# Load-completion waits of the Vector and Tensor engines in the mixture-of-experts kernel (`experts_kernel`)

A Trainium2 kernel in raw Bass, reviewed for correctness before it was run.

## The reference

~~~python
import numpy as np
import jax
import jax.numpy as jnp
def _softmax(x, axis=-1):
    return jax.nn.softmax(x, axis=axis)
def _gelu(x):
    return jax.nn.gelu(x, approximate=True)
def _silu(x):
    return jax.nn.silu(x)
def _sigmoid(x):
    return jax.nn.sigmoid(x)
def _layernorm(x, axis=-1, eps=1e-05):
    m = jnp.mean(x, axis=axis, keepdims=True)
    v = jnp.var(x, axis=axis, keepdims=True)
    return (x - m) / jnp.sqrt(v + eps)
def _scatter_add(tgt, idx, src, axis=0):
    return tgt.at[idx].add(src)
def _segment_sum(src, seg, n):
    return jax.ops.segment_sum(src, seg, n)
kernel_name = 'mk_sandwich_d1_jaxref_r4_f92bd9'
def setup_inputs(seed: int=0):
    np.random.seed(seed)
    _w = jnp.asarray
    def _L0_attn_setup():
        import jax, jax.numpy as jnp
        import numpy as np
        EPS = float(np.finfo(np.float32).eps)
        B, S, F_, E, H = (8, 1024, 256, 256, 16)
        HD = E // H
        LAYER = 1
        LAMBDA_INIT = 0.8 - 0.6 * float(np.exp(-0.3 * (LAYER - 1)))
        SCALE = 1.0 / float(np.sqrt(E // 2))
        def _rms(x, g):
            return x * jax.lax.rsqrt(jnp.mean(x * x, axis=-1, keepdims=True) + EPS) * g
        key = jax.random.key(seed)
        ks = jax.random.split(key, 7)
        x = jax.random.normal(ks[0], (B, S, F_), jnp.float32)
        s = 0.02
        Wq = jax.random.normal(ks[1], (E, F_), jnp.float32) * s
        Wk = jax.random.normal(ks[2], (E, F_), jnp.float32) * s
        Wv = jax.random.normal(ks[3], (E, F_), jnp.float32) * s
        W1 = jax.random.normal(ks[4], (E, E), jnp.float32) * s
        W2 = jax.random.normal(ks[5], (E, E), jnp.float32) * s
        lambda_params = jnp.full((4,), 0.8, jnp.float32)
        g1 = jnp.ones((F_,), jnp.float32)
        g2 = jnp.ones((HD,), jnp.float32)
        g3 = jnp.ones((E,), jnp.float32)
        return dict(x=x, Wq=Wq, Wk=Wk, Wv=Wv, lambda_params=lambda_params, g1=g1, g2=g2, g3=g3, W1=W1, W2=W2)
    _L0_attn_in = _L0_attn_setup()
    def _L0_ffn_setup():
        import jax, jax.numpy as jnp
        import numpy as np
        B, S, D = (2, 512, 256)
        H, HKV = (16, 4)
        HD = D // H
        F, E, K = (512, 8, 2)
        THETA = 10000.0
        EPS = 1e-05
        def _rmsnorm(x, w):
            return x * jax.lax.rsqrt(jnp.mean(x * x, axis=-1, keepdims=True) + EPS) * w
        def _rope_cos_sin(seq_len, head_dim, theta):
            inv_freq = 1.0 / theta ** (jnp.arange(0, head_dim, 2, dtype=jnp.float32) / head_dim)
            freqs = jnp.arange(seq_len, dtype=jnp.float32)[:, None] * inv_freq
            return (jnp.cos(freqs), jnp.sin(freqs))
        def _apply_rope(x, cos, sin):
            x1, x2 = jnp.split(x, 2, axis=-1)
            c = cos[None, :, None, :]
            s = sin[None, :, None, :]
            return jnp.concatenate([x1 * c - x2 * s, x2 * c + x1 * s], axis=-1)
        key = jax.random.key(seed)
        ks = jax.random.split(key, 12)
        s = 0.02
        return {'hidden_states': jax.random.normal(ks[0], (B, S, D), jnp.float32), 'ln1_w': 1.0 + 0.1 * jax.random.normal(ks[1], (D,), jnp.float32), 'ln2_w': 1.0 + 0.1 * jax.random.normal(ks[2], (D,), jnp.float32), 'Wq': s * jax.random.normal(ks[3], (D, H * HD), jnp.float32), 'Wk': s * jax.random.normal(ks[4], (D, HKV * HD), jnp.float32), 'Wv': s * jax.random.normal(ks[5], (D, HKV * HD), jnp.float32), 'Wo': s * jax.random.normal(ks[6], (H * HD, D), jnp.float32), 'Wr': s * jax.random.normal(ks[7], (D, E), jnp.float32), 'Wg': s * jax.random.normal(ks[8], (E, D, F), jnp.float32), 'Wu': s * jax.random.normal(ks[9], (E, D, F), jnp.float32), 'Wd': s * jax.random.normal(ks[10], (E, F, D), jnp.float32)}
    _L0_ffn_in = _L0_ffn_setup()
    _d = {'L0_attn_x': _L0_attn_in['x'], 'L0_attn_Wq': _L0_attn_in['Wq'], 'L0_attn_Wk': _L0_attn_in['Wk'], 'L0_attn_Wv': _L0_attn_in['Wv'], 'L0_attn_lambda_params': _L0_attn_in['lambda_params'], 'L0_attn_g1': _L0_attn_in['g1'], 'L0_attn_g2': _L0_attn_in['g2'], 'L0_attn_g3': _L0_attn_in['g3'], 'L0_attn_W1': _L0_attn_in['W1'], 'L0_attn_W2': _L0_attn_in['W2'], 'L0_ffn_ln1_w': _L0_ffn_in['ln1_w'], 'L0_ffn_ln2_w': _L0_ffn_in['ln2_w'], 'L0_ffn_Wq': _L0_ffn_in['Wq'], 'L0_ffn_Wk': _L0_ffn_in['Wk'], 'L0_ffn_Wv': _L0_ffn_in['Wv'], 'L0_ffn_Wo': _L0_ffn_in['Wo'], 'L0_ffn_Wr': _L0_ffn_in['Wr'], 'L0_ffn_Wg': _L0_ffn_in['Wg'], 'L0_ffn_Wu': _L0_ffn_in['Wu'], 'L0_ffn_Wd': _L0_ffn_in['Wd']}
    _x0 = _d['L0_attn_x']
    _d['L0_attn_x'] = jax.random.normal(jax.random.fold_in(jax.random.key(seed), 1), (8, 1024, 256), dtype=_x0.dtype)
    del _x0
    return _d
def reference(L0_attn_x, L0_attn_Wq, L0_attn_Wk, L0_attn_Wv, L0_attn_lambda_params, L0_attn_g1, L0_attn_g2, L0_attn_g3, L0_attn_W1, L0_attn_W2, L0_ffn_ln1_w, L0_ffn_ln2_w, L0_ffn_Wq, L0_ffn_Wk, L0_ffn_Wv, L0_ffn_Wo, L0_ffn_Wr, L0_ffn_Wg, L0_ffn_Wu, L0_ffn_Wd):
    def _L0_attn_ref(x, Wq, Wk, Wv, lambda_params, g1, g2, g3, W1, W2):
        import jax, jax.numpy as jnp
        import numpy as np
        EPS = float(np.finfo(np.float32).eps)
        B, S, F_, E, H = (8, 1024, 256, 256, 16)
        HD = E // H
        LAYER = 1
        LAMBDA_INIT = 0.8 - 0.6 * float(np.exp(-0.3 * (LAYER - 1)))
        SCALE = 1.0 / float(np.sqrt(E // 2))
        def _rms(x, g):
            return x * jax.lax.rsqrt(jnp.mean(x * x, axis=-1, keepdims=True) + EPS) * g
        b, s_len, _ = x.shape
        xn = _rms(x, g1)
        Q = jnp.einsum('bsf,ef->bse', xn, Wq).reshape(b, s_len, H, HD)
        K = jnp.einsum('bsf,ef->bse', xn, Wk).reshape(b, s_len, H, HD)
        V = jnp.einsum('bsf,ef->bse', xn, Wv).reshape(b, s_len, H, HD)
        pQ = jax.nn.elu(Q)
        pK = jax.nn.elu(K)
        Q1, Q2 = jnp.split(pQ, 2, axis=-1)
        K1, K2 = jnp.split(pK, 2, axis=-1)
        kv1 = jnp.einsum('bshe,bshd->bsed', K1, V) * SCALE
        kv2 = jnp.einsum('bshe,bshd->bsed', K2, V) * SCALE
        w1 = jnp.einsum('bshe,bsed->bshd', Q1, kv1)
        w2 = jnp.einsum('bshe,bsed->bshd', Q2, kv2)
        lmb = jnp.exp(lambda_params[0] * lambda_params[1]) - jnp.exp(lambda_params[2] * lambda_params[3]) + LAMBDA_INIT
        attn = w1 - lmb * w2
        attn = (1.0 - LAMBDA_INIT) * _rms(attn, g2)
        attn = attn.reshape(b, s_len, E)
        attn = _rms(attn, g3) + attn
        h = jax.nn.gelu(jnp.einsum('bse,fe->bsf', attn, W1), approximate=False)
        out = jnp.einsum('bsf,ef->bse', h, W2) + attn
        return out
    def _L0_ffn_ref(hidden_states, ln1_w, ln2_w, Wq, Wk, Wv, Wo, Wr, Wg, Wu, Wd):
        import jax, jax.numpy as jnp
        import numpy as np
        B, S, D = (2, 512, 256)
        H, HKV = (16, 4)
        HD = D // H
        F, E, K = (512, 8, 2)
        THETA = 10000.0
        EPS = 1e-05
        def _rmsnorm(x, w):
            return x * jax.lax.rsqrt(jnp.mean(x * x, axis=-1, keepdims=True) + EPS) * w
        def _rope_cos_sin(seq_len, head_dim, theta):
            inv_freq = 1.0 / theta ** (jnp.arange(0, head_dim, 2, dtype=jnp.float32) / head_dim)
            freqs = jnp.arange(seq_len, dtype=jnp.float32)[:, None] * inv_freq
            return (jnp.cos(freqs), jnp.sin(freqs))
        def _apply_rope(x, cos, sin):
            x1, x2 = jnp.split(x, 2, axis=-1)
            c = cos[None, :, None, :]
            s = sin[None, :, None, :]
            return jnp.concatenate([x1 * c - x2 * s, x2 * c + x1 * s], axis=-1)
        b, s, d = hidden_states.shape
        residual = hidden_states
        h = _rmsnorm(hidden_states, ln1_w)
        q = (h @ Wq).reshape(b, s, H, HD)
        k = (h @ Wk).reshape(b, s, HKV, HD)
        v = (h @ Wv).reshape(b, s, HKV, HD)
        cos, sin = _rope_cos_sin(s, HD, THETA)
        q = _apply_rope(q, cos, sin)
        k = _apply_rope(k, cos, sin)
        rep = H // HKV
        k = jnp.repeat(k, rep, axis=2)
        v = jnp.repeat(v, rep, axis=2)
        scores = jnp.einsum('bqhd,bkhd->bhqk', q, k) / np.sqrt(HD).astype(np.float32)
        causal = jnp.tril(jnp.ones((s, s), dtype=bool))
        scores = jnp.where(causal[None, None], scores, jnp.finfo(scores.dtype).min)
        attn = jax.nn.softmax(scores, axis=-1)
        ctx = jnp.einsum('bhqk,bkhd->bqhd', attn, v).reshape(b, s, H * HD)
        attn_out = ctx @ Wo
        h = jnp.clip(residual + attn_out, -100.0, 100.0)
        residual = h
        hn = _rmsnorm(h, ln2_w)
        flat = hn.reshape(b * s, d)
        logits = flat @ Wr
        probs = jax.nn.softmax(logits, axis=-1)
        topv, topi = jax.lax.top_k(probs, K)
        topv = topv / jnp.sum(topv, axis=-1, keepdims=True)
        w = jnp.sum(jax.nn.one_hot(topi, E, dtype=flat.dtype) * topv[..., None], axis=1)
        g = jnp.einsum('td,edf->etf', flat, Wg)
        u = jnp.einsum('td,edf->etf', flat, Wu)
        a = jax.nn.silu(g) * u
        o = jnp.einsum('etf,efd->etd', a, Wd)
        moe_out = jnp.einsum('te,etd->td', w, o).reshape(b, s, d)
        out = jnp.clip(residual + moe_out, -100.0, 100.0)
        return out
    x = L0_attn_x
    x = x + _layernorm(_L0_attn_ref(_layernorm(x, axis=-1), L0_attn_Wq, L0_attn_Wk, L0_attn_Wv, L0_attn_lambda_params, L0_attn_g1, L0_attn_g2, L0_attn_g3, L0_attn_W1, L0_attn_W2), axis=-1)
    x = x + _layernorm(_L0_ffn_ref(_layernorm(x, axis=-1), L0_ffn_ln1_w, L0_ffn_ln2_w, L0_ffn_Wq, L0_ffn_Wk, L0_ffn_Wv, L0_ffn_Wo, L0_ffn_Wr, L0_ffn_Wg, L0_ffn_Wu, L0_ffn_Wd), axis=-1)
    return x
_drawn_inputs = setup_inputs
def setup_inputs(seed=0):
    import zlib
    import numpy as np
    out = dict(_drawn_inputs(seed))
    spreads = {'L0_attn_lambda_params': (0.800000011920929, 0.2),
     'L0_attn_g1': (1.0, 0.2),
     'L0_attn_g2': (1.0, 0.2),
     'L0_attn_g3': (1.0, 0.2)}
    factors = {'L0_ffn_ln1_w': 8.0,
     'L0_ffn_ln2_w': 8.0,
     'L0_ffn_Wq': 8.0,
     'L0_ffn_Wk': 8.0,
     'L0_ffn_Wv': 8.0,
     'L0_ffn_Wo': 8.0,
     'L0_ffn_Wr': 8.0,
     'L0_ffn_Wg': 8.0,
     'L0_ffn_Wu': 8.0,
     'L0_ffn_Wd': 7.996}
    for name, (base, spread) in spreads.items():
        noise = np.random.default_rng([zlib.crc32(name.encode()), seed]).standard_normal(out[name].shape)
        drawn = base * np.exp(spread * noise) if base else spread * noise
        out[name] = jnp.asarray(drawn.astype(out[name].dtype))
    for name, factor in factors.items():
        out[name] = (out[name] * factor).astype(out[name].dtype)
    return out
~~~

## The kernel before

This version deadlocked:

~~~text
DeadlockException: Deadlock detected!
simulate(): machine quiescent with 52 timeline(s) still parked — deadlock:
  core 0 I-3953: parked on SemWait { wait: SyncWait { sync_type: semaphore, id: 209, ant_name: Some("m_y"), wait_mode: sem_ge_imm, wait_value: Some(2), wait_reg: None }, receive_overhead_ns: 0 }
  core 0 I-3995: parked on SemWait { wait: SyncWait { sync_type: semaphore, id: 205, ant_name: Some("m_yvar"), wait_mode: sem_ge_imm, wait_value: Some(2), wait_reg: None }, receive_overhead_ns: 35 }
  core 0 I-3997: parked on DeviceAcquire { device: Engine { engine: Pool, component: WAIT_STAGE }, role: OTHER, parts: DeviceParts { mask: 65535, mode: 0 } }
  core 0 I-3999: parked on DeviceAcquire { device: Engine { engine: Pool, component: WAIT_STAGE }, role: OTHER, parts: DeviceParts { mask: 65535, mode: 0 } }
  core 0 I-4001: parked on DeviceAcquire { device: Engine { engine: Pool, component: WAIT_STAGE }, role: OTHER, parts: DeviceParts { mask: 65535, mode: 0 } }
  core 0 I-4003: parked on DeviceAcquire { device: Engine { engine: Pool, component: WAIT_STAGE }, role: OTHER, parts: DeviceParts { mask: 65535, mode: 0 } }
  core 0 I-4005: parked on DeviceAcquire { device: Engine { engine: Pool, component: WAIT_STAGE }, role: OTHER, parts: DeviceParts { mask: 65535, mode: 0 } }
  core 0 I-4007: parked on DeviceAcquire { device: Engine { engine: Pool, component: WAIT_STAGE }, role: OTHER, parts: DeviceParts { mask: 65535, mode: 0 } }
[cut]
~~~

Parts that the change does not touch are left out, as marked.

~~~python
from contextlib import ExitStack
import numpy as np
import concourse.bass as bass
from concourse import mybir
F32 = mybir.dt.float32
BF16 = mybir.dt.bfloat16
U32 = mybir.dt.uint32
ALU = mybir.AluOpType
ACT = mybir.ActivationFunctionType
AX = mybir.AxisListType
P = 128
B, S, D = 8, 1024, 256
NT = S // P
FC = D // P
H, HD = 16, 16
HKV = 4
G = H // HKV
KV = HKV * HD
NQKV = D + 2 * KV
E, F = 8, 512
FK = F // P
CH = 4
LN_EPS = 1e-5
EPS1 = float(np.finfo(np.float32).eps)
LAMBDA_INIT = 0.8 - 0.6 * float(np.exp(-0.3 * 0))
SCALE1 = 1.0 / float(np.sqrt(D // 2))
SCALE2 = 0.25
THETA = 10000.0
MASKED = -1e30
Q_PART = [0, 0, 0, 1, 1, 2]
K_PART = [0, 1, 2, 0, 1, 0]
NSLOT = len(Q_PART)
MROW = NSLOT * HD
KROWS = MROW + 3
# ... lines 35 to 43 left out
class Signals:
    def __init__(self, nc, ctx, names, prefix):
        self.all = []
        self.table = {}
        for name in names.split():
            s = Signal(ctx.enter_context(nc.semaphore(prefix + name)))
# ... lines 50 to 53 left out
def attention_kernel(nc, a, dram):
    ctx = ExitStack()
    with ctx:
        def sb(name, shape, dt=F32):
            return ctx.enter_context(nc.sbuf_tensor(name, shape, dt))
        def ps(name, shape, dt=F32):
            return ctx.enter_context(nc.psum_tensor(name, shape, dt))
# ... lines 61 to 81 left out
        X = sb("X", [P, NT, D])
        AT = sb("AT", [P, NT, D])
        A2 = sb("A2", [P, NT, D])
        O1 = sb("O1", [P, NT, D])
        HS = sb("HS", [P, NT, D])
        XN = sb("XN", [P, 2, D])
        XT = sb("XT", [P, 2, FC, P])
        EX = sb("EX", [P, 2, 2 * D])
        QK = sb("QK", [P, 2, 2 * D])
        VS = sb("VS", [P, 2, D])
        KP = sb("KP", [P, 2, D])
        KVS = sb("KVS", [P, D])
        SQ = sb("SQ", [P, 2, D])
# ... lines 95 to 98 left out
        QST = workb[:, 0:H * S].rearrange("p (h s) -> p h s", h=H)
        QTS = workb[:, H * S:H * S + 3 * FC * S].rearrange("p (j c s) -> p j c s", j=3, c=FC)
        KST = sb("KST", [P, HKV, S], BF16)
        KTS = sb("KTS", [KV, 3, S], BF16)
        A2T = sb("A2T", [P, FC, CH * P])
        HT = sb("HT", [P, 2, FC, CH * P])
        Q2 = sb("Q2", [P, 2, D + KV])
        RA = sb("RA", [P, D + KV])
        RB = sb("RB", [P, D + KV])
        PT = sb("PT", [P, 2, 3, D + KV], BF16)
        V1 = sb("V1", [P, NT, HKV, 32])
        PR = sb("PR", [P, 8, 512])
        OT = sb("OT", [P, 512])
        RC = sb("RC", [P, 4, G])
        NM = sb("NM", [P, NT, G])
        NMR = sb("NMR", [P, NT, G])
        MT = sb("MT", [P, NT, 3, G], BF16)
        MR = sb("MR", [3 * G, S], BF16)
        CTX = O1
        H2 = A2
        FL = AT
# ... lines 120 to 122 left out
        MS = sb("MS", [P, NT, H])
        R16 = sb("R16", [P, NT, H])
        LG = sb("LG", [P, NT, E])
# ... lines 126 to 130 left out
        MX = ps("MX", [P, 2, 2, 512])
        SP_ = ps("SP_", [P, 2, 512])
        OA = ps("OA", [P, 512])
        OB = ps("OB", [P, 512])
# ... lines 135 to 140 left out
        arrive = ctx.enter_context(nc.semaphore("batch_arrive"))
        go = {n: ctx.enter_context(nc.semaphore("batch_go_" + n)) for n in ("act", "dve", "pe", "pool")}
# ... lines 143 to 145 left out
        NWLOAD = 5 + 3 + 1 + 1 + 2 + 3 + 1 + 1
        phases = 5
        STEPS = 3 * CH
        PPS = -(-G * NT // STEPS)
# ... lines 150 to 242 left out
        def _(pool):
# ... lines 244 to 287 left out
            with pool.Fori(0, B) as b:
# ... lines 289 to 303 left out
                R = R16[:, :, :].rearrange("p t h -> p (t h)")
# ... lines 305 to 800 left out
                                         MT[:, qt].rearrange("p j h -> p (j h)"), identb[:, :])
                    sg["nm"].by(m)
                    state["piece"] += 1
                def scores(g, c, kt, h):
                    n = state["n"]
                    q0 = max(0, kt - CH * c) * P
                    diag = kt >= CH * c
                    if n >= 2:
                        pe.wait_ge(sg["exp"].sem, n - 1)
                    m = pe.matmul(SP_[:, n % 2, q0:512], KST[0:KROWS, g, kt * P:(kt + 1) * P],
                                  QST[0:KROWS, g * G + h, c * 512 + q0:(c + 1) * 512], start=True, stop=not diag)
                    if diag:
                        m = pe.matmul(SP_[:, n % 2, q0:q0 + P], identb[:, :], mask_kq[:, :], start=False, stop=True)
                    sg["s"].by(m)
                    state["n"] += 1
                def weighted_values(k, g, c, kt):
                    q0 = max(0, kt - CH * c) * P
                    pe.wait_ge(sg["exp"].sem, G * (k + 1))
                    if kt == 0 and k > 0:
                        pe.wait_ge(sg["ot"].sem, 2 * g + c)
                    last = kt == CH * (c + 1) - 1
                    for h in range(G):
                        m = pe.matmul(OA[32 * h:32 * (h + 1), q0:512], V1[:, kt, g, :], PR[:, (G * k + h) % 8, q0:512],
                                      start=kt == 0, stop=last, tile_position=(0, 32 * h))
                    sg["pv"].by(m)
                def turn_out(i):
                    pe.wait_ge(sg["ot"].sem, i + 1)
                    if i >= 1:
                        pe.wait_ge(sg["ctx"].sem, i)
                    for q in range(CH):
                        m = pe.transpose(OB[:, q * P:(q + 1) * P], OT[:, q * P:(q + 1) * P], ident[:, :])
                    sg["otp"].by(m)
                pe.wait_ge(sg["qst"].sem, 16 * NSLOT)
                pe.wait_ge(sg["kst"].sem, 16 * NSLOT)
                pieces = [(h, qt) for h in range(G) for qt in range(NT)]
                for h, qt in pieces:
                    max_piece(0, h, qt)
                max_rows(0)
                order = list(steps())
                for k, (g, c, kt) in enumerate(order):
                    s = k % STEPS
                    if s == 0:
                        pe.wait_ge(sg["mrow"].sem, 48 * (g + 1))
                    scores(g, c, kt, 0)
                    scores(g, c, kt, 1)
                    if k >= 1:
                        weighted_values(k - 1, *order[k - 1])
                    scores(g, c, kt, 2)
                    scores(g, c, kt, 3)
                    if g + 1 < HKV:
                        for h, qt in pieces[PPS * s:PPS * (s + 1)]:
                            max_piece(g + 1, h, qt)
                        if s == STEPS - 1:
                            max_rows(g + 1)
                    if s == 1 and g >= 1:
                        turn_out(2 * g - 1)
                    if s == CH + 1:
                        turn_out(2 * g)
                weighted_values(len(order) - 1, *order[-1])
                turn_out(2 * HKV - 1)
                sg["otp"].settle(pe)
                end_phase(pe, 4)
                for t in range(NT + 1):
                    if t < NT:
                        if t >= 2:
                            pe.wait_ge(sg["cT"].sem, t - 1)
                        sg["tpc"].by(transpose_tile(SP_[:, t % 2], CTX[:, t]))
                    if t >= 1:
                        u = t - 1
                        pe.wait_ge(sg["cT"].sem, u + 1)
                        if u >= 2:
                            pe.wait_ge(sg["h2"].sem, u - 1)
                        for k in range(FC):
                            m = pe.matmul(OAB(u)[:, 0:D], XT[:, u % 2, k], wo[:, k, :], start=k == 0, stop=k == FC - 1)
                        sg["wo"].by(m)
                for t in range(NT + 1):
                    if t < NT:
                        pe.wait_ge(sg["fl"].sem, t + 1)
                        if t >= 2:
                            pe.wait_ge(sg["fT"].sem, t - 1)
                        else:
                            pe.wait_ge(sg["cT"].sem, NT)
                        sg["tpf"].by(transpose_tile(SP_[:, t % 2], FL[:, t]))
                    if t >= 1:
                        u = t - 1
                        pe.wait_ge(sg["fT"].sem, u + 1)
                        for k in range(FC):
                            m = pe.matmul(MX[:, 0, 0, u * E:(u + 1) * E], XN[:, u % 2, k * P:(k + 1) * P], wr[:, k, :],
                                          start=k == 0, stop=k == FC - 1)
                        sg["lg"].by(m)
                sg["lg"].settle(pe)
                end_batch(pe, "pe")
def experts_kernel(nc, a, dram, out):
    ctx = ExitStack()
    with ctx:
        def sb(name, shape, dt=F32):
            return ctx.enter_context(nc.sbuf_tensor(name, shape, dt))
        def ps(name, shape, dt=F32):
            return ctx.enter_context(nc.psum_tensor(name, shape, dt))
        wg = sb("wg", [P, E, FC, F])
        wu = sb("wu", [P, E, FC, F])
        wd = sb("wd", [P, E, FK, D])
        identm = sb("identm", [P, P])
        nhalfm = sb("nhalfm", [P, 2])
        FLm = sb("FLm", [P, 2, D])
        X1m = sb("X1m", [P, 2, D])
        ACC = sb("ACC", [P, 2, D])
        W8m = sb("W8m", [P, 2, E])
        FT = sb("FT", [P, 2, FC, P])
        AG = sb("AG", [P, 2, F])
        AGT = sb("AGT", [P, 2, FK, P])
        bs = sb("bs", [P, 2, 6])
        mvm = sb("mvm", [P, 2, 2])
        cf = sb("cf", [P, 4, 2])
        GU = ps("GU", [P, 2, 2, F])
        TA = ps("TA", [P, 2, 512])
        DN = ps("DN", [P, 2, 512])
        sg = Signals(nc, ctx, "loaded tpf fT gu silu ag tpa agT down acc yclip ystat yvar coef step norm y stored", "m_")
        setup = Signals(nc, ctx, "wload ident", "ms_")
        arrive = ctx.enter_context(nc.semaphore("pair_arrive"))
        go = {n: ctx.enter_context(nc.semaphore("pair_go_" + n)) for n in ("act", "dve", "pe", "pool")}
        def end_pair(eng, own):
            eng.sem_inc(arrive, 1)
            eng.wait_ge(go[own], 1)
            eng.sem_clear(go[own])
        block = ctx.enter_context(nc.Block())
        fl, x1, h2, w8 = (dram[n].rearrange("(i j p) f -> i p j f", j=2, p=P) for n in ("flat", "x1", "h2", "w8"))
        od = out.rearrange("b (i j p) f -> (b i) p j f", j=2, p=P)
        NI = B * NT // 2
        NS = 2 * E
        @block.sync
        def _(sp):
            w = setup["wload"]
            w.by(sp.dma_start(wg[:, :], a["L0_ffn_Wg"].rearrange("e (c p) f -> p e c f", p=P)), 16)
            w.by(sp.dma_start(wu[:, :], a["L0_ffn_Wu"].rearrange("e (c p) f -> p e c f", p=P)), 16)
            w.by(sp.dma_start(wd[:, :], a["L0_ffn_Wd"].rearrange("e (c p) f -> p e c f", p=P)), 16)
            with sp.Fori(0, NI) as i:
                for dst, src in ((FLm, fl), (X1m, x1), (ACC, h2), (W8m, w8)):
                    sg["loaded"].by(sp.dma_start(dst[:, :, :], src[bass.ds(i, 1)].squeeze(0)), 16)
                sp.wait_ge(sg["y"].sem, 2)
                sg["stored"].by(sp.dma_start(od[bass.ds(i, 1)].squeeze(0), X1m[:, :, :]), 16)
                sp.wait_ge(sg["stored"].sem, 16)
                sp.wait_ge(arrive, len(go))
                for s in (arrive, *(x.sem for x in sg.all)):
                    sp.sem_clear(s)
                for s in go.values():
                    sp.sem_inc(s, 1)
        @block.gpsimd
        def _(pool):
            setup["ident"].by(pool.memset(identm[:, :], 0.0))
            setup["ident"].by(pool.memset(nhalfm[:, :], -0.5))
            setup["ident"].settle(pool)
            setup["ident"].by(pool.affine_select(out=identm[:, :], in_=identm[:, :], compare_op=ALU.not_equal, fill=1.0,
                                               base=0, pattern=[[-1, P]], channel_multiplier=1))
            with pool.Fori(0, NI) as i:
                pool.wait_ge(sg["yvar"].sem, 2)
                st = sg["step"].sem
                pool.tensor_scalar(cf[:, 0, :], mvm[:, :, 1], 1.0, LN_EPS, ALU.mult, ALU.add).then_inc(st, 1)
                pool.wait_ge(st, 1)
                pool.tensor_tensor(cf[:, 1, :], cf[:, 0, :], nhalfm[:, :], ALU.pow).then_inc(st, 1)
                pool.wait_ge(st, 2)
                pool.tensor_tensor(cf[:, 2, :], cf[:, 1, :], mvm[:, :, 0], ALU.mult).then_inc(st, 1)
                pool.wait_ge(st, 3)
                pool.tensor_scalar(cf[:, 3, :], cf[:, 2, :], -1.0, 0.0, ALU.mult, ALU.add).then_inc(st, 1)
                for j in range(2):
                    pool.wait_ge(sg["norm"].sem, j + 1)
                    pool.tensor_tensor(X1m[:, j], X1m[:, j], ACC[:, j], ALU.add).then_inc(sg["y"].sem, 1)
                pool.wait_ge(sg["y"].sem, 2)
                end_pair(pool, "pool")
        @block.scalar
        def _(act):
            with act.Fori(0, NI) as i:
                for j in range(2):
                    act.wait_ge(sg["tpf"].sem, j + 1)
                    act.activation(FT[:, j].rearrange("p c s -> p (c s)"), TA[:, j, 0:D], ACT.Copy).then_inc(sg["fT"].sem, 1)
                for s in range(NS):
                    act.wait_ge(sg["gu"].sem, s + 1)
                    if s >= 2:
                        act.wait_ge(sg["tpa"].sem, s - 1)
                    act.activation(AG[:, s % 2], GU[:, s % 2, 0], ACT.Silu).then_inc(sg["silu"].sem, 1)
                    if s >= 1:
                        act.wait_ge(sg["tpa"].sem, s)
                        if s >= 3:
                            act.wait_ge(sg["down"].sem, s - 2)
                        act.activation(AGT[:, (s - 1) % 2].rearrange("p c s -> p (c s)"), TA[:, (s - 1) % 2],
                                       ACT.Copy).then_inc(sg["agT"].sem, 1)
                s = NS
                act.wait_ge(sg["tpa"].sem, s)
                act.wait_ge(sg["down"].sem, s - 2)
                act.activation(AGT[:, (s - 1) % 2].rearrange("p c s -> p (c s)"), TA[:, (s - 1) % 2],
                               ACT.Copy).then_inc(sg["agT"].sem, 1)
                act.wait_ge(sg["step"].sem, 4)
                for j in range(2):
                    act.activation(ACC[:, j], ACC[:, j], ACT.Identity, bias=cf[:, 3, j:j + 1],
                                   scale=cf[:, 1, j:j + 1]).then_inc(sg["norm"].sem, 1)
                act.wait_ge(sg["norm"].sem, 2)
                end_pair(act, "act")
        @block.vector
        def _(dve):
            with dve.Fori(0, NI) as i:
                dve.wait_ge(sg["loaded"].sem, 664)
                for s in range(NS + 2):
                    if s < NS:
                        dve.wait_ge(sg["silu"].sem, s + 1)
                        dve.tensor_tensor(AG[:, s % 2], GU[:, s % 2, 1], AG[:, s % 2], ALU.mult).then_inc(sg["ag"].sem, 1)
                    if s >= 2:
                        u = s - 2
                        j, e = u // E, u % E
                        dve.wait_ge(sg["down"].sem, u + 1)
                        if e >= 1:
                            dve.wait_ge(sg["acc"].sem, u)
                        dve.scalar_tensor_tensor(out=ACC[:, j], in0=DN[:, u % 2, 0:D], scalar=W8m[:, j, e:e + 1], in1=ACC[:, j],
                                                 op0=ALU.mult, op1=ALU.add).then_inc(sg["acc"].sem, 1)
                dve.wait_ge(sg["acc"].sem, NS)
                for j in range(2):
                    dve.tensor_scalar(ACC[:, j], ACC[:, j], 100.0, -100.0, ALU.min, ALU.max).then_inc(sg["yclip"].sem, 1)
                dve.wait_ge(sg["yclip"].sem, 2)
                for j in range(2):
                    dve.bn_stats(bs[:, j], ACC[:, j]).then_inc(sg["ystat"].sem, 1)
                dve.wait_ge(sg["ystat"].sem, 2)
                for j in range(2):
                    dve.bn_aggr(mvm[:, j], bs[:, j]).then_inc(sg["yvar"].sem, 1)
                dve.wait_ge(sg["yvar"].sem, 2)
                end_pair(dve, "dve")
        @block.tensor
        def _(pe):
            pe.wait_ge(setup["wload"].sem, 48)
            pe.wait_ge(setup["ident"].sem, 3)
            with pe.Fori(0, NI) as i:
                pe.wait_ge(sg["loaded"].sem, 664)
                for j in range(2):
                    for c in range(FC):
                        m = pe.transpose(TA[:, j, c * P:(c + 1) * P], FLm[:, j, c * P:(c + 1) * P], identm[:, :])
                    m.then_inc(sg["tpf"].sem, 1)
                for s in range(NS + 2):
                    if s < NS:
                        j, e = s // E, s % E
                        if e == 0:
                            pe.wait_ge(sg["fT"].sem, j + 1)
                        if s >= 2:
                            pe.wait_ge(sg["ag"].sem, s - 1)
                        for x, w in enumerate((wg, wu)):
                            for c in range(FC):
                                m = pe.matmul(GU[:, s % 2, x], FT[:, j, c], w[:, e, c], start=c == 0, stop=c == FC - 1)
                        m.then_inc(sg["gu"].sem, 1)
                    if 1 <= s <= NS:
                        u = s - 1
                        pe.wait_ge(sg["ag"].sem, u + 1)
                        if u < 2:
                            pe.wait_ge(sg["fT"].sem, 2)
                        else:
                            pe.wait_ge(sg["agT"].sem, u - 1)
                        for c in range(FK):
                            m = pe.transpose(TA[:, u % 2, c * P:(c + 1) * P], AG[:, u % 2, c * P:(c + 1) * P], identm[:, :])
                        m.then_inc(sg["tpa"].sem, 1)
                    if s >= 2:
                        u = s - 2
                        e = u % E
                        pe.wait_ge(sg["agT"].sem, u + 1)
                        if u >= 2:
                            pe.wait_ge(sg["acc"].sem, u - 1)
                        for c in range(FK):
                            m = pe.matmul(DN[:, u % 2, 0:D], AGT[:, u % 2, c], wd[:, e, c], start=c == 0, stop=c == FK - 1)
                        m.then_inc(sg["down"].sem, 1)
                pe.wait_ge(sg["acc"].sem, NS)
                end_pair(pe, "pe")
_INS = ["L0_attn_x", "L0_attn_Wq", "L0_attn_Wk", "L0_attn_Wv", "L0_attn_lambda_params", "L0_attn_g1", "L0_attn_g2",
        "L0_attn_g3", "L0_attn_W1", "L0_attn_W2", "L0_ffn_ln1_w", "L0_ffn_ln2_w", "L0_ffn_Wq", "L0_ffn_Wk", "L0_ffn_Wv",
        "L0_ffn_Wo", "L0_ffn_Wr", "L0_ffn_Wg", "L0_ffn_Wu", "L0_ffn_Wd"]
def rope_table():
    inv = (1.0 / np.float32(THETA) ** (np.arange(0, HD, 2, dtype=np.float32) / np.float32(HD))).astype(np.float32)
    ang = (np.arange(S, dtype=np.float32)[:, None] * inv).astype(np.float32)
    c, s = np.cos(ang).astype(np.float32), np.sin(ang).astype(np.float32)
    return np.concatenate([c, c, -s, s], axis=1)
def build(nc, a, out):
    dram = {}
    for name, shape, dt in (("x1", [B * S, D], F32), ("h2", [B * S, D], F32), ("flat", [B * S, D], F32),
                            ("w8", [B * S, E], F32), ("qd", [3, D, S], BF16), ("kd", [3, KV, S], BF16)):
        dram[name] = nc.dram_tensor("scratch_" + name, shape, dt, kind="Internal").ap()
    attention_kernel(nc, a, dram)
    experts_kernel(nc, a, dram, out)
def kernel(**inputs):
    import concourse.bacc as bacc
    from concourse.bass_utils import run_bass_kernel_spmd
    nc = bacc.Bacc("TRN2", target_bir_lowering=False, num_devices=1)
    arrays = {"in_" + n: np.ascontiguousarray(inputs[n]) for n in _INS}
    arrays["in_rope"] = rope_table()
    a = {n[3:]: nc.dram_tensor(n, v.shape, mybir.dt.from_np(v.dtype), kind="ExternalInput").ap() for n, v in arrays.items()}
    out = nc.dram_tensor("out", (B, S, D), F32, kind="ExternalOutput").ap()
    build(nc, a, out)
    r = run_bass_kernel_spmd(nc, [arrays], core_ids=[0])
    return r.results[0]["out"]
~~~

## The change

The experts kernel goes through the 8192 tokens in 32 trips of two 128-token tiles. On each trip SP loads the normalised activations, the first-layer result, the residual and the routing weights. PE, ACT and DVE then pipeline sixteen tile-and-expert steps, and Pool and ACT finish the layer norm and the residual add. The edit sets the threshold at which DVE and PE take the trip's four input loads as landed, counting 16 per load.

~~~diff
--- before.py
+++ after.py
@@ -997,9 +997,9 @@
                 end_pair(act, "act")
         @block.vector
         def _(dve):
             with dve.Fori(0, NI) as i:
-                dve.wait_ge(sg["loaded"].sem, 664)
+                dve.wait_ge(sg["loaded"].sem, 64)
                 for s in range(NS + 2):
                     if s < NS:
                         dve.wait_ge(sg["silu"].sem, s + 1)
                         dve.tensor_tensor(AG[:, s % 2], GU[:, s % 2, 1], AG[:, s % 2], ALU.mult).then_inc(sg["ag"].sem, 1)
@@ -1026,9 +1026,9 @@
         def _(pe):
             pe.wait_ge(setup["wload"].sem, 48)
             pe.wait_ge(setup["ident"].sem, 3)
             with pe.Fori(0, NI) as i:
-                pe.wait_ge(sg["loaded"].sem, 664)
+                pe.wait_ge(sg["loaded"].sem, 64)
                 for j in range(2):
                     for c in range(FC):
                         m = pe.transpose(TA[:, j, c * P:(c + 1) * P], FLm[:, j, c * P:(c + 1) * P], identm[:, :])
                     m.then_inc(sg["tpf"].sem, 1)
~~~

## The check

The check is the build for the chip, then a run in the instruction-level simulator with its race detector on. The run must end, and the outputs must be finite and agree with the reference within bounds. The ways it can end:

A. it passes
B. a data race: two accesses to the same memory (SBUF, PSUM or DRAM) that nothing orders, a PSUM bank conflict among them
C. a semaphore race: a wait that different increments can meet, or an increment or clear that is not ordered with a wait and can change what the wait sees
D. deadlock or hang: instructions wait on each other for ever, whether the build finds the cycle, the simulator stops, or the run times out
E. NaN or inf turns up in an output or on the way
F. wrong values: finite, but they differ from the reference by more than the check allows
G. a read of memory that was never written or still holds another tile's data, or an access out of bounds
H. the build refuses the kernel: no space, an operand or instruction that the hardware rules do not allow, or a check of the builder such as low-precision accumulation
I. the chip stops the program with an error

## The review, before the run

**The changed count.** Each trip issues four loads: `for dst, src in ((FLm, fl), (X1m, x1), (ACC, h2), (W8m, w8))`. Each adds 16, so `loaded` ends at 64. SP clears every signal in `sg.all` at the end of a trip, so the count restarts from zero. The old 664 could never be reached. 64 is the full total, so no subset of the loads can meet it, although the four share one semaphore. The Trainium skill's page "DMA: Bandwidth & Descriptors" says that only the full increment proves the data landed. ACT and Pool have no `loaded` wait. ACT is ordered through `tpf`, and Pool through `yvar` from DVE, which waited for 64.

**Progress through the steps.**
- PE fills `GU[:, s % 2]` after `ag >= s-1`, transposes u=s-1 after `ag >= u+1`, then runs the down product u=s-2 after `agT >= u+1`.
- ACT at s needs `gu >= s+1`, then `tpa >= s`, and `down >= s-2` from s=3.
- DVE at s needs `silu >= s+1`, then `down >= s-1`.
- At s=4: PE needs ag 3, ag 4, agT 3 and acc 1. All come from s=3 or earlier on the other engines.
- Tail: PE s=16 gives tpa 16 and down 15; ACT's epilogue needs tpa 16 and down 14 and gives agT 16; PE s=17 gives down 16; DVE gives acc 16. No cycle.

**Buffers used again.**
- `AG[:, s%2]`: ACT waits `tpa >= s-1`, so the transpose of s-2 has read it. DVE's in-place product follows `silu`.
- `AGT`: the copy of u=s-1 waits `down >= s-2`, which covers u=s-3, the last user of that half.
- `TA`: u<2 waits `fT >= 2`, so both FT copies are done; later u waits `agT >= u-1`.
- `DN`: `acc >= u-1` covers DVE's read of u-2.
- `ACC`: adjacent experts are ordered by `acc >= u`; e=0 of the second tile touches another half. Clip, statistics and aggregation each wait for the previous stage. ACT rewrites ACC after `step >= 4`, which follows `yvar`.
- `X1m`: SP waits `stored >= 16` before going round.

**PSUM banks.** GU takes four banks, TA two, DN two: eight in all. ACT reads `GU[:, s%2, 0]` and DVE reads `GU[:, s%2, 1]`, which are different banks, while PE fills the other pair. TA and DN alternate banks. Each accumulation group has its own bank and runs from start to stop without another group in between.

**Trip boundary.** Every final increment is waited for by an engine before it arrives:
- PE waits acc 16.
- DVE waits yvar 2.
- ACT waits norm 2.
- Pool waits y 2.
- SP waits stored 16.

SP waits for arrive 4, clears, then raises each `go`. An engine clears its own `go` before its next arrival, and SP cannot raise it again before that arrival. No clear meets a live wait.

**Shapes and values.** `(i j p)` gives 32 trips of `[128, 2, 256]`, and `(b i)` of the output merges with matching strides. The gate and up products contract D in two chunks, the down product F in four. ACC starts as the residual, gains the routed sums, is clipped to ±100, normalised with eps 1e-5 and added to X1m, as in the reference. With the scaled weights the clip bites often, but values stay finite. Pool chains its small operations with `step` waits, and `nhalfm` is settled before use.

**Setup.** PE waits 48 for three weight loads and 3 for the identity. SBUF use is about 96 KiB of weights plus small buffers.

**Least trusted place.** The attention kernel's left-out lines decide top-2 routing from steep scores, and their values cannot be checked here. The deadlock report shows SP and Pool parked on expert signals, so the attention kernel appears to have run to its end. Its score, value and turn-out waits that are visible are consistent. The expert instructions past the old wait had not run before, but the build had already accepted them.

A 0.84, B 0.03, C 0.03, D 0.02, E 0.01, F 0.05, G 0.01, H 0.005, I 0.005

Forecast: A

## The result

The version passed the check.

## Why

**The earlier run decides.** The two printed versions differ only in two thresholds, 664 and 64. The first ended in `Deadlock detected!`; the second passed.

Each trip makes four loads of 16 on `loaded`, so the count stops at 64. In code order, SP issues the loads and then stands at `sp.wait_ge(sg["y"].sem, 2)`. DVE stands at the `loaded` wait that opens its trip, ahead of the increments of `yvar`. Pool stands at `pool.wait_ge(sg["yvar"].sem, 2)`, ahead of the increments of `y`. With 664, SP waited for Pool, Pool for DVE, and DVE for a number no instruction could produce. SP's clear lies past its own wait, so by the code this was the first trip. The report's `m_y` and `m_yvar` waits fit; the waits on `loaded` do not appear in its printed part.

**Why 64 is sound.** It is the whole total, so all four loads must have finished. SP then runs `for s in (arrive, *(x.sem for x in sg.all)):` with `sp.sem_clear(s)`, and the next trip counts from zero.
- A threshold of 48 on the shared semaphore could have been met by early parts of several loads with one still in flight. The Trainium skill, "DMA: Bandwidth & Descriptors", gives that arithmetic for two DMAs on one semaphore. Not run here.
- Without the clear, the second trip would start at 64, so its wait could pass before its loads landed. Not run.

**Both edits are needed.** Had DVE kept 664, PE would transpose, fill `GU` for s=0 and s=1, then park in s=1 at `pe.wait_ge(sg["ag"].sem, u + 1)` with u=0, because DVE makes `ag`. Had PE kept 664, ACT would park at its first `tpf` wait and DVE at its first `silu` wait. Neither was run.

**The code behind the wait.** The step pipeline had not run before.
- `GU`: PE waits for `ag >= s-1`, so DVE's product of s-2 is done, and that product follows ACT's read through `silu`.
- `AG`: ACT waits for `tpa >= s-1`, the transposes of s-2.
- `TA`: `agT >= u-1` means the copy of u-2 has left the bank.
- `DN`: `acc >= u-1` means the sum of u-2 has read it.
- `AGT`: `down >= s-2` covers the product of s-3. PE also issues that product before the transposes that bring `tpa` to s, which ACT awaits as well, so the printed code does not show that one less would race; not run.

**The end of the trip.** The last value of each signal that the trip raises is awaited by some engine before SP sees `arrive` at four: `acc` 16, `yvar` 2, `norm` 2, `y` 2 and `stored` 16 close the chains. SP holds X1m until `sp.wait_ge(sg["stored"].sem, 16)`. Without that wait, SP could have cleared `stored` before the store's increment; not run.

**Values.** The pass covers the whole program, so the routing and the DRAM scratch between the two kernels also held on the check's inputs. The evidence does not settle which left-out lines order that scratch, nor how far the outputs stayed from the bounds.

## On a chip

No chip run is shown. By the Trainium skill, "ScalarE: Activation LUTs", the chip evaluates activation functions from piecewise cubic tables with a per-function error budget; the `Silu` values and the margin to the bounds on a chip are not shown here. The totals that each trip's increments add up to do not depend on timing.

## The review in hindsight

The forecast was right. The step that decided it is the count: "Each adds 16, so `loaded` ends at 64", joined to the clear at the end of each trip and to the remark that 64 is the full total, so no subset can meet it. That closes both the old deadlock and the risk of four loads on one semaphore.

The walk through s=4 and the tail mattered as much, because the old wait had kept the step pipeline from ever running.

There are two gaps. The review never asked what orders the attention kernel's DRAM writes of `x1`, `h2`, `flat` and `w8` before these loads. The writes are in lines left out, so it could not have closed the point, but it should have listed it as open. It also did not say that changing only one of the two waits would still have deadlocked. The pass settles the first for this run; the second follows from the `ag` waits if DVE is left at 664, and from the `tpf` and `silu` waits if PE is.

## What to carry to other kernels

When a wait threshold changes, add up the increments that can reach it between two clears, and when several DMAs in flight together share the semaphore, require the wait to count all of them in full. Find every engine that holds the same threshold, since one engine left at an unreachable value can stop the rest. A repaired deadlock exposes code that has never run, so walk the waits behind it, through the last steps and the trip boundary, as if it were new.
